# A change to a kernel

A Trainium2 kernel in raw Bass. Each change is traced through the code before it is run; then its result is given, and at the end why.

## The inputs

From the reference program:

~~~python
kernel_name = 'mk_decoder_preln_d2_seqx_r8_e20e03'
~~~

The reference program's inputs, by name, type and shape:

~~~text
x: float32 [64, 128, 128]
ctx_1024: float32 [64, 120, 128]
fside_BxS2_0: float32 [64, 120]
L0_attn_Wq: float32 [128, 128]
L0_attn_Wk: float32 [128, 128]
L0_attn_Wv: float32 [128, 128]
L0_attn_Wp: float32 [128, 128]
L0_attn_bp: float32 [128]
L0_xattn_Wq: float32 [128, 128]
L0_xattn_bq: float32 [128]
L0_xattn_Wk: float32 [128, 128]
L0_xattn_bk: float32 [128]
L0_xattn_Wv: float32 [128, 128]
L0_xattn_bv: float32 [128]
L0_xattn_Wo: float32 [128, 128]
L0_xattn_bo: float32 [128]
L0_ffn_Wm: float32 [128, 128]
L0_ffn_bm: float32 [128]
L0_ffn_expert_emb: float32 [16, 16]
L0_ffn_W1: float32 [16, 16, 64]
L0_ffn_b1: float32 [16, 64]
L0_ffn_W2: float32 [16, 64, 16]
L0_ffn_b2: float32 [16, 16]
L0_ffn_Wo: float32 [128, 128]
L0_ffn_bo: float32 [128]
L1_attn_wq: float32 [128, 128]
L1_attn_bq: float32 [128]
L1_attn_wk: float32 [128, 128]
L1_attn_bk: float32 [128]
L1_attn_wv: float32 [128, 128]
L1_attn_bv: float32 [128]
L1_attn_wo: float32 [128, 128]
L1_attn_bo: float32 [128]
L1_attn_rot_cos: float32 [512, 4]
L1_attn_rot_sin: float32 [512, 4]
L1_xattn_in_proj_weight: float32 [384, 128]
L1_xattn_in_proj_bias: float32 [384]
L1_xattn_out_proj_weight: float32 [128, 128]
L1_xattn_out_proj_bias: float32 [128]
L1_ffn_norm_scale: float32 [128]
L1_ffn_w_router: float32 [8, 128]
L1_ffn_w_up: float32 [8, 512, 128]
L1_ffn_w_down: float32 [8, 128, 256]
~~~

## The kernel

This version passes the check below. Parts that the changes do not touch are left out, as marked.

~~~python
import math
from contextlib import ExitStack
import concourse.bass as bass
from concourse import mybir
F32, F32R = mybir.dt.float32, mybir.dt.float32r
ACT = mybir.ActivationFunctionType
ALU = mybir.AluOpType
AX = mybir.AxisListType
BATCH, SEQ, EMB, CTX = 64, 128, 128, 120
HEADS, HD = 16, 8
G = 2
class Step:
    def __init__(self, i, off):
        self.i, self.off, self.static, self.ring = i, off, isinstance(i, int), off % 2
    def back(self, n):
        return Step(self.i, self.off - n)
    def count(self, per_step, plus):
        return self.i * (2 * per_step) + (self.off * per_step + plus)
# ... lines 19 to 24 left out
def need(eng, sem, value):
    if not isinstance(value, int) or value > 0:
        eng.wait_ge(sem, value)
# ... lines 28 to 41 left out
def attention_phase(nc, kind, tag, x_sb, const, stacks, dram):
    cross = kind in ("cross", "weighted")
    linear, scrambled, weighted = kind == "linear", kind == "scrambled", kind == "weighted"
# ... lines 45 to 52 left out
    if scrambled:
# ... lines 54 to 56 left out
    n_max, n_sp, n_pool, n_shift = (4, 8, 4, 4) if scrambled else (5, 8, 7, 1)
    ctx = ExitStack()
    with ctx:
        def sb(name, shape, dt=F32):
            return ctx.enter_context(nc.sbuf_tensor(f"{tag}_{name}", shape, dt))
        sem = Semaphores(nc, ctx, tag)
        def sem2(name):
            return [sem(f"{name}{r}") for r in range(2)]
# ... lines 65 to 76 left out
        else:
            negmax, negmaxT = sb("negmax", [128, 2, 16 * G]), sb("negmaxT", [16 if scrambled else 16 * G, 2, 16 * G * HD if scrambled else SEQ], F32R)
        if scrambled:
            vT, v_stack = sb("vT", [128, 2, qn]), sb("v_stack", [32, 4 * qn])
            k_placed, q_placed, v_placed = sb("k_placed", [128, 2, 4 * qn], F32R), sb("q_placed", [32, 2, 4 * qn], F32R), sb("v_placed", [32, 2, 4 * qn])
# ... lines 82 to 88 left out
        banks = [ctx.enter_context(nc.psum_tensor(f"{tag}_bank{n}", [128, 512], F32)) for n in range(8)]
        misc, score_ps, scoreT_ps, out_ps, den_ps = banks[0:2], banks[2:4], banks[4:6], banks[6], banks[7]
        passed = {eng.engine: sem(f"passed_{name}") for name, eng in (("dve", nc.vector), ("pool", nc.gpsimd), ("pe", nc.tensor), ("sp", nc.sync))}
        weights_in, stats_done, mv_done = sem("weights_in"), sem("stats_done"), sem("mv_done")
        logvar_done, rstd_done, xn_done, x_biased = sem("logvar_done"), sem("rstd_done"), sem("xn_done"), sem("x_biased")
        xnT_mm, q_mm, k_mm, v_mm = sem("xnT_mm"), sem("q_mm"), sem("k_mm"), sem("v_mm")
        lnT_ready, vraw_ready, v_ready = sem("lnT_ready"), sem("vraw_ready"), sem("v_ready")
        qhi_ready, qlo_ready, khi_ready, klo_ready = sem("qhi_ready"), sem("qlo_ready"), sem("khi_ready"), sem("klo_ready")
        stack_sp, stack_pool = sem2("stack_sp"), sem2("stack_pool")
        scoresT_mm, probs_ready, values_mm = sem("scoresT_mm"), sem("probs_ready"), sem("values_mm")
        logden_ready, recip_ready, attended_ready = sem("logden_ready"), sem("recip_ready"), sem("attended_ready")
        y_mm, y_added = sem("y_mm"), sem("y_added")
        if cross:
            ctx_loaded, ctxT_mm, ctxT_ready = sem2("ctx_loaded"), sem("ctxT_mm"), sem("ctxT_ready")
        if linear:
            feat_act, feat_done = sem("feat_act"), sem("feat_done")
        else:
            max_in, shift_in = sem2("max_in"), sem2("shift_in")
            scores_mm, max_done, maxT_mm, maxT_ready = sem("scores_mm"), sem("max_done"), sem("maxT_mm"), sem("maxT_ready")
        if scrambled:
            max_spread_done, queries_made = sem("max_spread_done"), sem("queries_made")
            vT_ready, vback_mm, v_in = sem("vT_ready"), sem("vback_mm"), sem2("v_in")
            k_in, k_in_pool, q_in = sem2("k_in"), sem2("k_in_pool"), sem2("q_in")
            q_grouped, k_grouped, v_grouped = sem("q_grouped"), sem("k_grouped"), sem("v_grouped")
            rope_in, rope_mul, rope_add, rope_done = sem("rope_in"), sem("rope_mul"), sem("rope_add"), sem("rope_done")
        def head(tile, g, b, n):
            return tile[:, (g * G + b) * n:(g * G + b + 1) * n]
        def heads4(tile, g, b, n):
            if scrambled:
# ... lines 118 to 120 left out
        def rows_of(parts, r, part, j):
            return raw_words(parts[:, r, part, 64 * j:64 * j + 64] if scrambled else parts[32 * j:32 * j + 32, r, part, :])
# ... lines 123 to 127 left out
        def live(s):
            return not s.static or 0 <= s.off < steps_n
# ... lines 130 to 140 left out
        def pass_waits(eng):
            eng.sem_inc(passed[eng.engine], 1)
        with nc.Block() as block:
            @block.sync
            def _(sp):
                sp.dma_start(raw[:, 0, :] if scrambled else wq[:], dram["wq"]).then_inc(weights_in, 16)
                sp.dma_start(raw[:, 1, :] if scrambled else wk[:], dram["wk"]).then_inc(weights_in, 16)
# ... lines 148 to 150 left out
                if scrambled:
# ... lines 152 to 163 left out
                def load_ctx(s):
                    need(sp, ctxT_mm, s.count(1, -1))
                    pass_waits(sp)
# ... lines 167 to 170 left out
                def place_maxima(C):
                    sp.wait_ge(maxT_ready, C.count(1, 1))
                    pass_waits(sp)
                    need(sp, scoresT_mm, C.back(1).count(8, 0))
                    pass_waits(sp)
                    if scrambled:
# ... lines 177 to 181 left out
                def place_q(B):
                    r = B.ring
                    need(sp, scoresT_mm, B.back(1).count(8, 0))
                    pass_waits(sp)
# ... lines 186 to 190 left out
                    if scrambled:
# ... lines 192 to 194 left out
                def place_for_maxima(t):
                    r = t.ring
                    need(sp, scores_mm, t.back(1).count(8, 0))
                    pass_waits(sp)
                    sp.wait_ge(qhi_ready, t.count(1, 1))
                    if scrambled:
# ... lines 201 to 211 left out
                        place_q(t.back(1))
                    if cross and live(t.back(-1)):
                        load_ctx(t.back(-1))
                    if not linear and live(t):
                        place_for_maxima(t)
                run_steps(sp, step)
            @block.gpsimd
            def _(pool):
                pool.wait_ge(weights_in, 16 * n_weights)
                def step(t):
                    if not live(t):
                        return
                    r = t.ring
                    pool.wait_ge(xn_done, t.count(1, 1))
                    pool.tensor_tensor(x_sb[:, t.ds(G), :], x_sb[:, t.ds(G), :],
                                       bo[:].unsqueeze(1).broadcast_to([128, G, EMB]), ALU.add).then_inc(x_biased, 1)
                    need(pool, scoresT_mm, t.back(1).count(8, 0))
                    pool.wait_ge(khi_ready, t.count(1, 1))
                    pool.wait_ge(klo_ready, t.count(1, 1))
                    pass_waits(pool)
                    for rep, part in ((0, 0), (1, 1), (2, 0)):
                        if not scrambled:
                            pool.dma_start(raw_words(k_stack[r][32 * rep:32 * rep + 32, :4 * kn]), raw_words(k_parts[:, r, part, :])).then_inc(stack_pool[r], 16)
                        elif rep:
                            for j in range(4):
                                at = 32 * rep + 8 * j
                                pool.dma_start(raw_words(k_placed[at:at + 8, r, :]), rows_of(k_parts, r, part, j)).then_inc(k_in_pool[r], 16)
                    pool.wait_ge(qlo_ready, t.count(1, 1))
                    pass_waits(pool)
                    for j in range(4):
                        pool.dma_start(raw_words(q_blocks[r][64 + 8 * j:72 + 8 * j, j, :]), rows_of(q_parts, r, 1, j)).then_inc(stack_pool[r], 16)
                    if not scrambled:
                        pool.wait_ge(vraw_ready, t.count(1, 1))
                        need(pool, values_mm, t.back(1).count(8, 0))
                        pass_waits(pool)
                        if weighted:
                            a = const["abundance"][:keys, t.ds(G)].unsqueeze(2)
                            pool.tensor_tensor(v_sb[:keys, r], v_raw[:keys, r], a.broadcast_to([keys, G, EMB]), ALU.mult)
                            pool.tensor_tensor(den_w[:keys, r], const["ones"][:keys, 0:32].unsqueeze(1).broadcast_to([keys, G, 32]),
                                               a.broadcast_to([keys, G, 32]), ALU.mult).then_inc(v_ready, 1)
                        else:
                            pool.tensor_copy(v_sb[:keys, r], v_raw[:keys, r]).then_inc(v_ready, 1)
                run_steps(pool, step)
            @block.scalar
            def _(act):
                act.preload_act_table_set("natural_log_exp_and_others")
                act.wait_ge(weights_in, 16 * n_weights)
                if scrambled:
# ... lines 260 to 280 left out
                def high_parts(t):
                    r = t.ring
                    for w, (mm, hi, parts, bias, n) in enumerate(((q_mm, qhi_ready, q_parts, bq, qn), (k_mm, khi_ready, k_parts, bk, kn))):
                        src = misc[(pos["q"] + w) % 2][:, 0:n]
                        if linear:
                            act.wait_ge(feat_done, t.count(2, w + 1))
                            src = feat[:, r, w, 2, :]
                        else:
                            act.wait_ge(mm, t.count(1, 1))
                        need(act, stack_sp[r], t.half(16 * n_sp))
                        need(act, stack_pool[r], t.half(16 * n_pool))
                        if not linear:
                            need(act, max_in[r], t.half(16 * n_max))
                        if scrambled:
                            need(act, q_in[r], t.half(16 * 4))
                            need(act, k_in[r], t.half(16 * 4))
                            need(act, k_in_pool[r], t.half(16 * 8))
                        act.activation(parts[:, r, 0, :], src, ACT.Identity, bias=const["zero"][:] if linear else bias[:]).then_inc(hi, 1)
                def place_values(t):
                    act.wait_ge(vT_ready, t.count(1, 1))
                    need(act, v_grouped, t.count(1, -1))
                    for j in range(4):
                        act.dma_start(v_placed[8 * j:8 * j + 8, t.ring, :], vT[:, t.ring, 64 * j:64 * j + 64]).then_inc(v_in[t.ring], 16)
                def group_q(t):
                    act.wait_ge(q_in[t.ring], t.half(16 * 4, 1))
                    need(act, scores_mm, t.back(1).count(8, 0))
                    act.activation(grouped(q_hi[t.ring][0:32, :]), placed(q_placed[:, t.ring, :]), ACT.Copy).then_inc(q_grouped, 1)
                rstd_of(Step(0, 0))
                def step(t):
                    C = t.back(2)
                    r = t.ring
                    if not linear and live(C):
                        act.wait_ge(maxT_mm, C.count(1, 1))
                        need(act, shift_in[C.ring], C.half(16 * n_shift))
                        act.activation(negmaxT[:, C.ring, :], misc[0][0:negmaxT.shape[0], 0:negmaxT.shape[2]], ACT.Copy).then_inc(maxT_ready, 1)
                    if live(t):
                        if cross:
                            act.wait_ge(ctxT_mm, t.count(1, 1))
                            need(act, v_mm, t.count(1, -1))
                            act.activation(ctxT[:, r, :], misc[pos["ctxT"] % 2][:, 0:kn], ACT.Copy).then_inc(ctxT_ready, 1)
# ... lines 321 to 323 left out
                        if scrambled:
                            for b in range(G):
                                act.activation(lnT[:, r, :].rearrange("p (j g b r) -> p b g j r", j=4, g=4, b=G)[:, b],
                                               bank[:, b * SEQ:(b + 1) * SEQ].rearrange("p (g j r) -> p g j r", g=4, j=4), ACT.Copy).then_inc(lnT_ready, 1)
                        else:
                            act.activation(lnT[:, r, :], bank[:, 0:qn], ACT.Copy).then_inc(lnT_ready, G)
                    for slot in range(SLOTS):
                        n = slot - 2
                        if not linear and live(C) and n >= 0:
                            act.wait_ge(scoresT_mm, C.count(8, n + 1))
                            need(act, values_mm, C.count(8, n - 7))
                            act.activation(probs[:keys, n, :], scoreT_ps[n % 2][:keys, :], ACT.Exp, scale=scale).then_inc(probs_ready, 1)
                        if slot == 3 and linear and live(t):
                            features(t)
                        if slot == (4 if linear else 3) and live(t):
                            high_parts(t)
                        if slot == 3 and live(t.back(3)):
                            recip_of(t.back(3), 1)
                        if slot == 6 and scrambled and live(t):
                            place_values(t)
                        if slot == 6 and live(t.back(-1)):
                            rstd_of(t.back(-1))
                        if slot == 8 and live(C):
                            recip_of(C, 0)
                        if slot == 9 and scrambled and live(t):
                            group_q(t)
                run_steps(act, step)
            @block.vector
            def _(dve):
                dve.wait_ge(weights_in, 16 * n_weights)
                if scrambled:
                    ident = const["ident"][:]
                    dve.tensor_reduce(out=query_f[:], in_=ident.rearrange("p (f r) -> p f r", r=8), axis=AX.X, op=ALU.max).then_inc(queries_made, 1)
                    dve.tensor_reduce(out=query_r[:], in_=ident.rearrange("p (f r) -> p r f", r=8), axis=AX.X, op=ALU.max).then_inc(queries_made, 1)
                    dve.wait_ge(rope_in, 32)
                    turns = 0
                    for src, rows in ((raw, 128), (raw_b, 1)):
# ... lines 361 to 377 left out
                def stats_of(s):
# ... lines 379 to 381 left out
                    pass_waits(dve)
                    for b in range(G):
                        last = dve.bn_aggr(mv[:, s.ring, b, :], stats[:, s.ring, b, :])
                    last.then_inc(mv_done, 1)
                def normalise(s):
# ... lines 387 to 389 left out
                    for b in range(G):
                        last = dve.tensor_scalar(xn[:, s.ring, b, :], row_block(s, b), mv[:, s.ring, b, 0:1], rstd[:, s.ring, b:b + 1],
                                                 ALU.subtract, ALU.mult)
                    last.then_inc(xn_done, 1)
                def add_y(s, b):
                    dve.wait_ge(y_mm, s.count(2, b + 1))
                    dve.wait_ge(x_biased, s.count(1, 1))
                    dve.tensor_tensor(row_block(s, b), misc[pos[f"y{b}"] % 2][:, 0:EMB], row_block(s, b), ALU.add).then_inc(y_added, 1)
                def attend(s, b):
                    dve.wait_ge(recip_ready, s.count(2, b + 1))
                    need(dve, y_mm, s.count(2, b - 1))
                    def view(tile, order):
                        return tile.rearrange(f"p (j {order}) -> p j f r", j=4, f=16) if scrambled else tile
# ... lines 403 to 420 left out
                def take_values(t):
# ... lines 422 to 424 left out
                    if scrambled:
                        need(dve, v_in[r], t.half(16 * 4))
                        dve.tensor_scalar(vT[:, r, :], bank[:, 0:qn], bv[:, 0:1], None, ALU.add).then_inc(vT_ready, 1)
# ... lines 428 to 434 left out
                def group_values(B):
                    dve.wait_ge(v_in[B.ring], B.half(16 * 4, 1))
                    need(dve, vback_mm, B.count(1, 0))
                    dve.tensor_copy(grouped(v_stack[:]), placed(v_placed[:, B.ring, :])).then_inc(v_grouped, 1)
                def group_keys(B):
                    dve.wait_ge(k_in[B.ring], B.half(16 * 4, 1))
                    dve.wait_ge(k_in_pool[B.ring], B.half(16 * 8, 1))
                    need(dve, scoresT_mm, B.back(1).count(8, 0))
                    dve.tensor_copy(grouped(k_stack[B.ring][0:96, :]), placed(k_placed[0:96, B.ring, :])).then_inc(k_grouped, 1)
# ... lines 444 to 461 left out
                def mask(C, n):
                    dve.wait_ge(scoresT_mm, C.count(8, n + 1))
# ... lines 464 to 466 left out
                def step(t):
                    B, C, D = t.back(1), t.back(2), t.back(3)
                    for slot in range(SLOTS):
# ... lines 470 to 475 left out
                        if slot == 1 and scrambled and live(B):
# ... lines 477 to 489 left out
                        if slot == 7 and scrambled and live(B):
# ... lines 491 to 493 left out
                        if slot == 7 and scrambled and live(B):
# ... lines 495 to 502 left out
            def _(pe):
                pe.wait_ge(weights_in, 16 * n_weights)
                if scrambled:
                    pe.wait_ge(rope_done, 1)
                rows = 96 if linear else 97
                def used(name, s):
                    if name in ("q", "k") and linear:
                        return feat_act, s.count(2, 1 + (name == "k"))
                    return {
# ... lines 512 to 514 left out
                        "v": lambda: (vT_ready if scrambled else vraw_ready, s.count(1, 1)),
                        "vback": lambda: (v_ready, s.count(1, 1)),
                        "y1": lambda: (y_added, s.count(2, 2)), "y0": lambda: (y_added, s.count(2, 1)),
# ... lines 518 to 531 left out
                def project_out(s, b, t):
                    pe.wait_ge(attended_ready, s.count(2, b + 1))
                    take_bank(f"y{b}", t)
                    for j in range(4):
                        last = pe.matmul(misc[pos[f"y{b}"] % 2][:, 0:EMB], attended[:, b, j * SEQ:(j + 1) * SEQ], wo[:, j, :], start=(j == 0), stop=(j == 3))
                    last.then_inc(y_mm, 1)
                def transpose_maxima(C, t):
                    take_bank("maxT", t)
                    if scrambled:
# ... lines 541 to 546 left out
                def transpose_inputs(t):
                    r = t.ring
                    if cross:
                        pe.wait_ge(ctx_loaded[r], t.half(16, 1))
                        take_bank("ctxT", t)
                        for b in range(G):
                            last = pe.transpose(misc[pos["ctxT"] % 2][:, b * CTX:(b + 1) * CTX], ctx_in[:CTX, r, b, :], const["ident"][:CTX, :CTX])
                        last.then_inc(ctxT_mm, 1)
                    pe.wait_ge(xn_done, t.count(1, 1))
                    take_bank("xnT", t)
                    for b in range(G):
                        last = pe.transpose(misc[pos["xnT"] % 2][:, b * SEQ:(b + 1) * SEQ], xn[:, r, b, :], const["ident"][:])
                    last.then_inc(xnT_mm, 1)
# ... lines 560 to 568 left out
                def project_v(t):
# ... lines 570 to 573 left out
                    if scrambled:
                        pe.matmul(bank[:, 0:qn], wv[:], lnT[:, r, :], start=True, stop=True).then_inc(v_mm, 1)
                    else:
                        for b in range(G):
                            last = pe.matmul(bank[:keys, b * EMB:(b + 1) * EMB], source[:, r, b * keys:(b + 1) * keys], wv[:], start=True, stop=True)
                        last.then_inc(v_mm, 1)
                def transpose_values(B, t):
                    pe.wait_ge(v_grouped, B.count(1, 1))
                    take_bank("vback", t)
                    pass_waits(pe)
                    for b in range(G):
                        for g in range(4):
                            at = b * EMB + 32 * g
                            last = pe.transpose(misc[pos["vback"] % 2][:, at:at + 32], head(v_stack[:], g, b, SEQ), const["ident"][:32, :32])
                    last.then_inc(vback_mm, 1)
                def scores(B, n):
                    b, g = divmod(n, 4)
                    if n == 0:
                        pe.wait_ge(max_in[B.ring], B.half(16 * n_max, 1))
                        if scrambled:
# ... lines 594 to 597 left out
                def scores_transposed(C, n):
                    b, g = divmod(n, 4)
                    if n == 0:
# ... lines 601 to 604 left out
                        if scrambled:
                            pe.wait_ge(k_grouped, C.count(1, 1))
                    need(pe, probs_ready, C.count(8, n - 1))
                    pe.matmul(scoreT_ps[n % 2][:keys, :], head(k_stack[C.ring][0:rows], g, b, keys), heads4(q_blocks[C.ring][0:rows], g, b, SEQ),
                              start=True, stop=True).then_inc(scoresT_mm, 1)
# ... lines 610 to 622 left out
                def step(t):
                    B, C, D = t.back(1), t.back(2), t.back(3)
                    for slot in range(SLOTS):
# ... lines 626 to 641 left out
                        if slot == 6 and scrambled and live(B):
# ... lines 643 to 648 left out
GF = 4
TOK = GF * SEQ
class ExpertPhase:
    def __init__(self, nc, ctx, tag):
        self.nc, self.ctx, self.tag, self.steps_n = nc, ctx, tag, BATCH // GF
        self.sem = Semaphores(nc, ctx, tag)
    def sb(self, name, shape, dt=F32):
        return self.ctx.enter_context(self.nc.sbuf_tensor(f"{self.tag}_{name}", shape, dt))
    def live(self, s):
        return not s.static or 0 <= s.off < self.steps_n
# ... lines 659 to 667 left out
def experts_phase(nc, x_sb, const, ins):
    NH, NE, D, I = 8, 16, 16, 64
    with ExitStack() as ctx:
        ph = ExpertPhase(nc, ctx, "f0")
        sb, sem, live = ph.sb, ph.sem, ph.live
        wm, bm = sb("wm", [128, EMB]), sb("bm", [128, 1])
        emb = sb("emb", [128, NH * NE])
        w1_raw, w1_hi, w1 = sb("w1_raw", [96, NE * I]), sb("w1_hi", [96, NE * I], F32R), sb("w1", [96, NE * I], F32R)
        w2, b2 = sb("w2", [128, NE // 2, 32]), sb("b2", [128, 2])
        wo, bo = sb("wo", [128, EMB]), sb("bo", [128, EMB])
        spread = sb("spread", [128, 16, 128], F32R)
        gather = sb("gather", [128, 2, 32])
        rank = sb("rank", [128, NE])
        stats, mv = sb("stats", [128, 2, GF, 6]), sb("mv", [128, 2, GF, 2])
        logvar, rstd = sb("logvar", [128, 2, GF]), sb("rstd", [128, 2, GF])
        xn, lnT = sb("xn", [128, GF, EMB]), sb("lnT", [128, TOK])
        hT, h_parts = sb("hT", [128, TOK]), sb("h_parts", [128, 2, TOK], F32R)
        h_stack = [sb(f"h_stack{r}", [96, NH, TOK], F32R) for r in range(2)]
        top = sb("top", [128, 6, GF * NH])
        shifted, expd = sb("shifted", [128, TOK]), sb("expd", [128, TOK])
        first, second, keyed = sb("first", [128, TOK]), sb("second", [128, TOK]), sb("keyed", [128, TOK])
        chosen = sb("chosen", [128, TOK])
        wT = sb("wT", [128, 2, 2, TOK], F32R)
        act_out = sb("act_out", [128, 8, TOK])
        spread_sb = sb("spread_sb", [128, 2, TOK])
        prod = sb("prod", [128, 2, TOK])
        combT = sb("combT", [128, TOK])
        banks = [ctx.enter_context(nc.psum_tensor(f"f0_bank{n}", [128, 512], F32)) for n in range(8)]
        hid_ps, exp_ps, spread_ps, comb_ps, misc = banks[0:3], banks[3:5], banks[5], banks[6], banks[7]
        stack_free = sem("stack_free")
        stats_seen, loaded, zeroed, w1_split, prepared = sem("stats_seen"), sem("loaded"), sem("zeroed"), sem("w1_split"), sem("prepared")
        stats_done, mv_done, logvar_done, rstd_done, xn_done, x_biased = (sem(n) for n in (
            "stats_done", "mv_done", "logvar_done", "rstd_done", "xn_done", "x_biased"))
        xnT_mm, lnT_ready, h_mm, hT_ready, hhi_ready, hlo_ready = (sem(n) for n in (
            "xnT_mm", "lnT_ready", "h_mm", "hT_ready", "hhi_ready", "hlo_ready"))
        stacked = [sem(f"stacked{r}") for r in range(2)]
        logits_mm, shifted_ready, expd_ready, route_seq, first_ready, sum_ready = (sem(n) for n in (
            "logits_mm", "shifted_ready", "expd_ready", "route_seq", "first_ready", "sum_ready"))
        second_ready, pool_seq, chosen_ready, wT_mm, whi_ready, wT_ready = (sem(n) for n in (
            "second_ready", "pool_seq", "chosen_ready", "wT_mm", "whi_ready", "wT_ready"))
        hid_mm, act_ready, exp_mm, spread_mm, spread_ready, prod_ready, comb_mm, comb_ready, y_mm, y_added = (sem(n) for n in (
            "hid_mm", "act_ready", "exp_mm", "spread_mm", "spread_ready", "prod_ready", "comb_mm", "comb_ready", "y_mm", "y_added"))
        sums_done = sem("sums_done")
        N_LOADS = 18
        def act_out_of(s, n):
            return act_out[:, n % 8, :]
        def grp(ap):
            return ap.rearrange("p (q e) -> p q e", e=NE)
        def per_head(n):
            return top[:, n, :].unsqueeze(2).broadcast_to([128, GF * NH, NE])
        def blk(s, k):
            return (s, k) if k >= 0 else (s.back(1), k + 16)
        with nc.Block() as block:
            @block.sync
            def _(sp):
                for dst, name in ((wm, "wm"), (bm, "bm"), (emb, "emb"), (w2, "w2"), (b2, "b2"), (wo, "wo"), (gather, "gather")):
                    sp.dma_start(dst[:], ins[f"f0_{name}"]).then_inc(loaded, 16)
                sp.dma_start(bo[:], ins["f0_bo"].broadcast_to([128, EMB])).then_inc(loaded, 16)
                sp.dma_start(rank[:], ins["f0_rank"].broadcast_to([128, NE])).then_inc(loaded, 16)
# ... lines 727 to 729 left out
                for row in (D, 64 + D):
                    sp.dma_start(w1_raw[row:row + 1, :], ins["f0_b1"]).then_inc(loaded, 16)
                    for r in range(2):
                        sp.dma_start(raw_words(h_stack[r][row:row + 1, :, :]), const["ones"][0:NH * TOK // 128, :]).then_inc(loaded, 16)
                def step(t):
                    if live(t):
                        need(sp, hid_mm, t.back(1).count(64, 0))
                        sp.sem_inc(stack_free, 1)
                        sp.wait_ge(hlo_ready, t.count(1, 1))
                        for rep, part in enumerate((0, 1, 0)):
                            sp.dma_start(raw_words(h_stack[t.ring][32 * rep:32 * rep + D, :, :]), raw_words(h_parts[:, part, :])) \
# ... lines 741 to 766 left out
            def _(act):
# ... lines 768 to 775 left out
                def step(t):
                    M = t.back(1)
                    for k in range(16):
# ... lines 779 to 794 left out
                        if live(t) and k == 15:
                            act.wait_ge(wT_mm, t.count(1, 1))
                            act.activation(wT[:, t.ring, 0, :], misc[:], ACT.Copy).then_inc(whi_ready, 1)
                        if live(M):
                            for p in range(4):
                                n = 4 * k + p
                                act.wait_ge(hid_mm, M.count(64, n + 1))
                                need(act, exp_mm, M.count(64, n - 7))
                                act.activation(act_out_of(M, n), hid_ps[n % 3][:], ACT.Gelu).then_inc(act_ready, 1)
                ph.run_steps(act, step)
            @block.vector
            def _(dve):
                dve.wait_ge(prepared, 1)
                dve.tensor_copy(spread[:].rearrange("p a (e o) -> p (a e) o", o=16), const["ident"][:].unsqueeze(2).broadcast_to([128, 128, 16]))
# ... lines 809 to 814 left out
                def stats_of(s):
# ... lines 816 to 819 left out
                    for b in range(GF):
                        last = dve.bn_aggr(mv[:, s.ring, b, :], stats[:, s.ring, b, :])
                    last.then_inc(mv_done, 1)
                def normalise(s):
                    dve.wait_ge(rstd_done, s.count(1, 1))
                    dve.wait_ge(mv_done, s.count(1, 1))
                    need(dve, xnT_mm, s.count(1, 0))
                    for b in range(GF):
                        last = dve.tensor_scalar(xn[:, b, :], row_block(s, b), mv[:, s.ring, b, 0:1], rstd[:, s.ring, b:b + 1], ALU.subtract, ALU.mult)
                    last.then_inc(xn_done, 1)
                stats_of(Step(0, 0))
                normalise(Step(0, 0))
                SEQ_N = 9
                def link(ins_, s, n):
                    ins_.then_inc(route_seq, 1)
                    dve.wait_ge(route_seq, s.count(SEQ_N, n))
                def weigh(s, k):
                    dve.wait_ge(exp_mm, s.count(64, 4 * k + 4))
                    dve.wait_ge(spread_ready, s.count(16, k + 1))
                    need(dve, comb_mm, s.count(16, k - 1))
                    dve.scalar_tensor_tensor(out=prod[:, k % 2, :], in0=exp_ps[k % 2][:], scalar=b2[:, k % 2:k % 2 + 1], in1=spread_sb[:, k % 2, :],
                                             op0=ALU.add, op1=ALU.mult).then_inc(prod_ready, 1)
                def route(t, k):
                    ranks = rank[:].unsqueeze(1).broadcast_to([128, GF * NH, NE])
                    if k == 6:
                        dve.wait_ge(logits_mm, t.count(1, 1))
                        need(dve, pool_seq, t.count(3, 0))
                        link(dve.tensor_reduce(out=top[:, 0, :], in_=grp(misc[:]), axis=AX.X, op=ALU.max), t, 1)
                        dve.tensor_tensor(grp(shifted[:]), grp(misc[:]), per_head(0), ALU.subtract).then_inc(shifted_ready, 1)
                    if k == 7:
                        dve.wait_ge(shifted_ready, t.count(1, 1))
                        link(dve.scalar_tensor_tensor(out=grp(keyed[:]), in0=grp(shifted[:]), scalar=0.0, in1=ranks, op0=ALU.is_equal, op1=ALU.mult), t, 2)
                        link(dve.tensor_reduce(out=top[:, 3, :], in_=grp(keyed[:]), axis=AX.X, op=ALU.max), t, 3)
                    if k == 8:
                        link(dve.tensor_tensor(grp(first[:]), grp(keyed[:]), per_head(3), ALU.is_equal), t, 4)
                    if k == 9:
                        dve.wait_ge(expd_ready, t.count(1, 1))
                        link(dve.scalar_tensor_tensor(out=shifted[:], in0=first[:], scalar=-3.0e38, in1=shifted[:], op0=ALU.mult, op1=ALU.add), t, 5)
                        link(dve.tensor_reduce(out=top[:, 4, :], in_=grp(shifted[:]), axis=AX.X, op=ALU.max), t, 6)
                    if k == 10:
                        link(dve.tensor_tensor(grp(second[:]), grp(shifted[:]), per_head(4), ALU.is_equal), t, 7)
                        link(dve.tensor_tensor(grp(keyed[:]), grp(second[:]), ranks, ALU.mult), t, 8)
                    if k == 11:
                        link(dve.tensor_reduce(out=top[:, 5, :], in_=grp(keyed[:]), axis=AX.X, op=ALU.max), t, 9)
                        dve.tensor_tensor(grp(second[:]), grp(keyed[:]), per_head(5), ALU.is_equal).then_inc(second_ready, 1)
                    if k == 12:
                        dve.tensor_reduce(out=top[:, 1, :], in_=grp(expd[:]), axis=AX.X, op=ALU.add).then_inc(sums_done, 1)
                        dve.wait_ge(sums_done, t.count(1, 1))
                        dve.reciprocal(top[:, 2, :], top[:, 1, :]).then_inc(sum_ready, 1)
                def step(t):
                    M, O = t.back(1), t.back(2)
                    for k in range(16):
                        if live(M):
                            dve.wait_ge(spread_mm, M.count(16, k + 1))
                            need(dve, prod_ready, M.count(16, k - 1))
                            dve.tensor_copy(spread_sb[:, k % 2, :], spread_ps[:]).then_inc(spread_ready, 1)
                        s, kb = blk(M, k - 1)
                        if live(s):
                            weigh(s, kb)
                        if k == 2 and live(O):
                            dve.wait_ge(comb_mm, O.count(16, 16))
                            need(dve, y_mm, O.count(1, 0))
                            dve.tensor_copy(combT[:], comb_ps[:]).then_inc(comb_ready, 1)
                        if k == 0 and live(t.back(-1)):
                            stats_of(t.back(-1))
                        if k == 4 and live(t):
                            dve.wait_ge(hhi_ready, t.count(1, 1))
                            dve.wait_ge(hT_ready, t.count(1, 1))
                            need(dve, stacked[t.back(1).ring], (t.back(1).half(48, 1)) if not t.static or t.off > 0 else 0)
                            dve.tensor_tensor(h_parts[:, 1, :], hT[:], h_parts[:, 0, :], ALU.subtract).then_inc(hlo_ready, 1)
                        if live(t) and 6 <= k <= 12:
                            route(t, k)
                        if k == 8 and live(O):
                            dve.wait_ge(y_mm, O.count(1, 1))
                            dve.wait_ge(x_biased, O.count(1, 1))
                            xs = x_sb[:, O.ds(GF), :].rearrange("p b e -> p (b e)")
                            dve.tensor_tensor(xs, misc[:], xs, ALU.add).then_inc(y_added, 1)
                        if k == 13 and live(t.back(-1)):
                            normalise(t.back(-1))
                        if k == 15 and live(t):
                            dve.wait_ge(whi_ready, t.count(1, 1))
                            dve.tensor_tensor(wT[:, t.ring, 1, :], misc[:], wT[:, t.ring, 0, :], ALU.subtract).then_inc(wT_ready, 1)
                ph.run_steps(dve, step)
            @block.tensor
            def _(pe):
                pe.wait_ge(prepared, 2)
                def first_layer(s, n):
                    need(pe, act_ready, s.count(64, (0, -2, -1)[n] if n < 3 else n - 2))
                    pe.matmul(hid_ps[n % 3][:], w1[:, 128 * (n % 8):128 * (n % 8) + 128], h_stack[s.ring][:, n // 8, :],
                              start=True, stop=True).then_inc(hid_mm, 1)
                def second_layer(s, k):
                    pe.wait_ge(act_ready, s.count(64, 4 * k + 4))
                    need(pe, prod_ready, s.count(16, k - 1))
                    for q in range(4):
                        n = 4 * k + q
                        pe.matmul(exp_ps[k % 2][32 * q:32 * q + 32, :], w2[:, n % 8, :], act_out_of(s, n), start=True, stop=True,
                                  tile_position=(0, 32 * q)).then_inc(exp_mm, 1)
                def combine(s, k):
                    j = k // 2
                    pe.wait_ge(prod_ready, s.count(16, k + 1))
                    if k == 0:
                        need(pe, comb_ready, s.count(1, 0))
                    q = j // 2
                    pe.matmul(comb_ps[32 * q:32 * q + 32, :], gather[:, j % 2, :], prod[:, k % 2, :], start=(k % 4 == 0), stop=(k % 4 == 3),
                              tile_position=(0, 32 * q)).then_inc(comb_mm, 1)
                def step(t):
                    M, O = t.back(1), t.back(2)
                    for k in range(16):
                        if k == 1 and live(t):
                            pe.wait_ge(xn_done, t.count(1, 1))
                            need(pe, wT_ready, t.count(1, 0))
                            for b in range(GF):
                                last = pe.transpose(misc[:, b * SEQ:(b + 1) * SEQ], xn[:, b, :], const["ident"][:])
                            last.then_inc(xnT_mm, 1)
# ... lines 934 to 936 left out
                        if k == 5 and live(t):
                            pe.wait_ge(hT_ready, t.count(1, 1))
                            for b in range(GF):
                                last = pe.matmul(misc[:, b * SEQ:(b + 1) * SEQ], hT[:, b * SEQ:(b + 1) * SEQ], emb[:], start=True, stop=True)
                            last.then_inc(logits_mm, 1)
                        if k == 7 and live(O):
                            pe.wait_ge(comb_ready, O.count(1, 1))
                            if live(t):
                                pe.wait_ge(shifted_ready, t.count(1, 1))
                            elif t.static:
                                need(pe, wT_ready, ph.steps_n)
                            need(pe, y_added, O.count(1, 0))
                            for b in range(GF):
                                last = pe.matmul(misc[:, b * EMB:(b + 1) * EMB], combT[:, b * SEQ:(b + 1) * SEQ], wo[:], start=True, stop=True)
                            last.then_inc(y_mm, 1)
                        if k == 14 and live(t):
                            pe.wait_ge(pool_seq, t.count(3, 3))
                            pe.wait_ge(shifted_ready, t.count(1, 1))
                            if live(O):
                                need(pe, y_added, O.count(1, 1))
                            for b in range(GF):
                                last = pe.transpose(misc[:, b * SEQ:(b + 1) * SEQ], chosen[:, b * SEQ:(b + 1) * SEQ], const["ident"][:])
                            last.then_inc(wT_mm, 1)
                        if live(M):
                            if k == 0:
                                pe.wait_ge(stacked[M.ring], M.half(48, 1))
                                pe.wait_ge(wT_ready, M.count(1, 1))
                            first_layer(M, 4 * k)
                            first_layer(M, 4 * k + 1)
                            need(pe, spread_ready, M.count(16, k))
                            for part in range(2):
                                last = pe.matmul(spread_ps[:], spread[:, k, :], wT[:, M.ring, part, :], start=(part == 0), stop=(part == 1))
                            last.then_inc(spread_mm, 1)
                            first_layer(M, 4 * k + 2)
                        s, kb = blk(M, k - 1)
                        if live(s):
                            second_layer(s, kb)
                        if live(M):
                            first_layer(M, 4 * k + 3)
                        s, kb = blk(M, k - 2)
                        if live(s):
                            combine(s, kb)
                ph.run_steps(pe, step)
def mixture_phase(nc, x_sb, const, ins):
    NE, HID = 8, 256
    with ExitStack() as ctx:
        ph = ExpertPhase(nc, ctx, "f1")
        sb, sem, live = ph.sb, ph.sem, ph.live
        w_raw, w_hi, w_lo = sb("w_raw", [128, NE * 2 * HID]), sb("w_hi", [128, NE * 2 * HID], F32R), sb("w_lo", [128, NE * 2 * HID], F32R)
        wd, wr, norm_scale = sb("wd", [128, NE, 2, EMB]), sb("wr", [128, NE]), sb("norm_scale", [128, 1])
        rank = sb("rank", [128, NE])
        eps_both = sb("eps_both", [128, 1])
        stats, mv = sb("stats", [128, 2, GF, 6]), sb("mv", [128, 2, GF, 2])
        logvar, rstd = sb("logvar", [128, 2, 2, GF]), sb("rstd", [128, 2, 2, GF])
        xn, xr = sb("xn", [128, GF, EMB]), sb("xr", [128, GF, EMB])
        xT, x_hi, x_lo = sb("xT", [128, TOK]), sb("x_hi", [128, 2, TOK], F32R), sb("x_lo", [128, 2, TOK], F32R)
        shifted, keyed = (sb(n, [128, GF * NE]) for n in ("shifted", "keyed"))
        first, second, chosen = (sb(n, [128, GF * NE]) for n in ("first", "second", "chosen"))
        weights = sb("weights", [128, 2, GF * NE])
        top = sb("top", [128, 7, GF])
        silu, h = sb("silu", [128, 2, TOK]), sb("h", [128, 4, TOK])
        banks = [ctx.enter_context(nc.psum_tensor(f"f1_bank{n}", [128, 512], F32)) for n in range(7)]
        gate_ps, u_ps, y_ps, misc = banks[0:2], banks[2:4], banks[4:6], banks[6]
        stats_seen, loaded, prepared, w_split, rest_seq = sem("stats_seen"), sem("loaded"), sem("prepared"), sem("w_split"), sem("rest_seq")
        stats_done, mv_done, logvar_done, rstd_done, xn_done, xr_done, skip_added = (sem(n) for n in (
            "stats_done", "mv_done", "logvar_done", "rstd_done", "xn_done", "xr_done", "skip_added"))
        xr_transposed, xT_ready, xhi_ready, xlo_ready, logits_mm, route_seq, second_exp, weights_ready = (sem(n) for n in (
            "xr_transposed", "xT_ready", "xhi_ready", "xlo_ready", "logits_mm", "route_seq", "second_exp", "weights_ready"))
        gate_mm, u_mm, silu_ready, h_ready, down_mm, y_added = (sem(n) for n in (
            "gate_mm", "u_mm", "silu_ready", "h_ready", "down_mm", "y_added"))
# ... lines 1007 to 1010 left out
        with nc.Block() as block:
# ... lines 1012 to 1061 left out
            def _(dve):
# ... lines 1063 to 1068 left out
                def stats_of(s):
# ... lines 1070 to 1073 left out
                    for b in range(GF):
                        last = dve.bn_aggr(mv[:, s.ring, b, :], stats[:, s.ring, b, :])
                    last.then_inc(mv_done, 1)
                def normalise(s):
# ... lines 1078 to 1081 left out
                    for dst, which, done in ((xr, 1, xr_done), (xn, 0, xn_done)):
                        for b in range(GF):
                            last = dve.tensor_scalar(dst[:, b, :], row_block(s, b), mv[:, s.ring, b, 0:1], rstd[:, s.ring, which, b:b + 1],
                                                     ALU.subtract, ALU.mult)
                        last.then_inc(done, 1)
# ... lines 1087 to 1118 left out
                def mix(s, e):
# ... lines 1120 to 1123 left out
                    else:
                        dve.wait_ge(y_added, s.count(NE, e))
                    for b in range(GF):
                        last = dve.scalar_tensor_tensor(out=row_block(s, b), in0=y_ps[e % 2][:, b * EMB:(b + 1) * EMB],
                                                        scalar=weights[:, s.ring, b * NE + e:b * NE + e + 1], in1=row_block(s, b),
                                                        op0=ALU.mult, op1=ALU.add)
                    last.then_inc(y_added, 1)
# ... lines 1131 to 1158 left out
            def _(pe):
# ... lines 1160 to 1165 left out
                def down(s, e):
                    pe.wait_ge(h_ready, s.count(16, 2 * e + 2))
                    need(pe, y_added, s.count(NE, e - 1))
                    for b in range(GF):
                        for c in range(2):
                            last = pe.matmul(y_ps[e % 2][:, b * EMB:(b + 1) * EMB], h[:, 2 * (e % 2) + c, b * SEQ:(b + 1) * SEQ], wd[:, e, c, :],
                                             start=(c == 0), stop=(c == 1))
                    last.then_inc(down_mm, 1)
                def step(t):
                    M = t.back(1)
                    for k in range(NE):
                        if k == 0 and live(t):
                            pe.wait_ge(xr_done, t.count(1, 1))
                            need(pe, route_seq, t.count(8, 0))
                            for b in range(GF):
                                last = pe.transpose(misc[:, b * SEQ:(b + 1) * SEQ], xr[:, b, :], const["ident"][:])
                            last.then_inc(xr_transposed, 1)
                        if k == 2 and live(t):
                            pe.wait_ge(xT_ready, t.count(1, 1))
                            pe.wait_ge(xhi_ready, t.count(1, 1))
                            for b in range(GF):
                                last = pe.matmul(misc[:, b * NE:(b + 1) * NE], xT[:, b * SEQ:(b + 1) * SEQ], wr[:], start=True, stop=True)
                            last.then_inc(logits_mm, 1)
# ... lines 1189 to 1228 left out
def setup_constants(nc, ctx, ins):
    def sb(name, shape, dt=F32):
        return ctx.enter_context(nc.sbuf_tensor(name, shape, dt))
# ... lines 1232 to 1236 left out
    with nc.Block() as block:
        @block.sync
        def _(sp):
            for part in range(4):
                n = BATCH // 4
                sp.dma_start(x_sb[:, part * n:(part + 1) * n, :], ins["x"][part * n:(part + 1) * n].rearrange("b s e -> s b e")).then_inc(loaded, 16)
# ... lines 1243 to 1258 left out
def setup_stacks(nc, ctx, tag):
    def sb(name, shape):
        return ctx.enter_context(nc.sbuf_tensor(f"{tag}_{name}", shape, F32R))
# ... lines 1262 to 1283 left out
def decoder(nc, ins, out, phases=ALL_PHASES):
    with ExitStack() as ctx:
# ... lines 1286 to 1296 left out
        attention_pair("stacks1", (("scrambled", "a1"), ("weighted", "c1")))
# ... lines 1298 to 1300 left out
        with nc.Block() as block:
            @block.sync
            def _(sp):
                for part in range(4):
                    n = BATCH // 4
                    sp.dma_start(out[part * n:(part + 1) * n].rearrange("b s e -> s b e"), x_sb[:, part * n:(part + 1) * n, :]).then_inc(stored, 16)
                sp.wait_ge(stored, 64)
def layouts(a):
# ... lines 1309 to 1313 left out
    def masked_out(wT):
        out = np.zeros((128, 4, 128), np.float32)
        for h in range(16):
            out[8 * h:8 * h + 8, h % 4] = wT[8 * h:8 * h + 8]
# ... lines 1318 to 1350 left out
~~~

## The check

Each version is built for the chip and then run in the instruction-level simulator with its race detector on. The run must end, and the outputs must be finite and agree with the reference within bounds. A version can fail by a data race, a semaphore race, a deadlock, NaN or inf, wrong values, a read of memory that it has not written, or a refusal by the build. The simulator fills memory that was never written with NaN and refuses most reads of bytes that still belong to an earlier tile.

## Change 1, to the kernel above

~~~diff
--- before.py
+++ after.py
@@ -689,7 +689,6 @@
         chosen = sb("chosen", [128, TOK])
         wT = sb("wT", [128, 2, 2, TOK], F32R)
         act_out = sb("act_out", [128, 8, TOK])
-        spread_sb = sb("spread_sb", [128, 2, TOK])
         prod = sb("prod", [128, 2, TOK])
         combT = sb("combT", [128, TOK])
         banks = [ctx.enter_context(nc.psum_tensor(f"f0_bank{n}", [128, 512], F32)) for n in range(8)]
@@ -705,8 +704,8 @@
             "logits_mm", "shifted_ready", "expd_ready", "route_seq", "first_ready", "sum_ready"))
         second_ready, pool_seq, chosen_ready, wT_mm, whi_ready, wT_ready = (sem(n) for n in (
             "second_ready", "pool_seq", "chosen_ready", "wT_mm", "whi_ready", "wT_ready"))
-        hid_mm, act_ready, exp_mm, spread_mm, spread_ready, prod_ready, comb_mm, comb_ready, y_mm, y_added = (sem(n) for n in (
-            "hid_mm", "act_ready", "exp_mm", "spread_mm", "spread_ready", "prod_ready", "comb_mm", "comb_ready", "y_mm", "y_added"))
+        hid_mm, act_ready, exp_mm, spread_mm, prod_ready, comb_mm, comb_ready, y_mm, y_added = (sem(n) for n in (
+            "hid_mm", "act_ready", "exp_mm", "spread_mm", "prod_ready", "comb_mm", "comb_ready", "y_mm", "y_added"))
         sums_done = sem("sums_done")
         N_LOADS = 18
         def act_out_of(s, n):
@@ -835,9 +834,9 @@
                     dve.wait_ge(route_seq, s.count(SEQ_N, n))
                 def weigh(s, k):
                     dve.wait_ge(exp_mm, s.count(64, 4 * k + 4))
-                    dve.wait_ge(spread_ready, s.count(16, k + 1))
+                    dve.wait_ge(spread_mm, s.count(16, k + 1))
                     need(dve, comb_mm, s.count(16, k - 1))
-                    dve.scalar_tensor_tensor(out=prod[:, k % 2, :], in0=exp_ps[k % 2][:], scalar=b2[:, k % 2:k % 2 + 1], in1=spread_sb[:, k % 2, :],
+                    dve.scalar_tensor_tensor(out=prod[:, k % 2, :], in0=exp_ps[k % 2][:], scalar=b2[:, k % 2:k % 2 + 1], in1=spread_ps[:],
                                              op0=ALU.add, op1=ALU.mult).then_inc(prod_ready, 1)
                 def route(t, k):
                     ranks = rank[:].unsqueeze(1).broadcast_to([128, GF * NH, NE])
@@ -869,10 +868,6 @@
                 def step(t):
                     M, O = t.back(1), t.back(2)
                     for k in range(16):
-                        if live(M):
-                            dve.wait_ge(spread_mm, M.count(16, k + 1))
-                            need(dve, prod_ready, M.count(16, k - 1))
-                            dve.tensor_copy(spread_sb[:, k % 2, :], spread_ps[:]).then_inc(spread_ready, 1)
                         s, kb = blk(M, k - 1)
                         if live(s):
                             weigh(s, kb)
@@ -914,6 +909,13 @@
                         n = 4 * k + q
                         pe.matmul(exp_ps[k % 2][32 * q:32 * q + 32, :], w2[:, n % 8, :], act_out_of(s, n), start=True, stop=True,
                                   tile_position=(0, 32 * q)).then_inc(exp_mm, 1)
+                def spread_weights(s, k):
+                    if k == 0:
+                        pe.wait_ge(wT_ready, s.count(1, 1))
+                    need(pe, prod_ready, s.count(16, k))
+                    for part in range(2):
+                        last = pe.matmul(spread_ps[:], spread[:, k, :], wT[:, s.ring, part, :], start=(part == 0), stop=(part == 1))
+                    last.then_inc(spread_mm, 1)
                 def combine(s, k):
                     j = k // 2
                     pe.wait_ge(prod_ready, s.count(16, k + 1))
@@ -960,17 +962,15 @@
                         if live(M):
                             if k == 0:
                                 pe.wait_ge(stacked[M.ring], M.half(48, 1))
-                                pe.wait_ge(wT_ready, M.count(1, 1))
-                            first_layer(M, 4 * k)
+                                first_layer(M, 4 * k)
                             first_layer(M, 4 * k + 1)
-                            need(pe, spread_ready, M.count(16, k))
-                            for part in range(2):
-                                last = pe.matmul(spread_ps[:], spread[:, k, :], wT[:, M.ring, part, :], start=(part == 0), stop=(part == 1))
-                            last.then_inc(spread_mm, 1)
-                            first_layer(M, 4 * k + 2)
                         s, kb = blk(M, k - 1)
                         if live(s):
                             second_layer(s, kb)
+                        if live(M):
+                            first_layer(M, 4 * k + 2)
+                        if live(s):
+                            spread_weights(s, kb)
                         if live(M):
                             first_layer(M, 4 * k + 3)
                         s, kb = blk(M, k - 2)
~~~

### Trace

1. The diff, hunk by hunk.
   - The SBUF tensor `spread_sb`, [128, 2, 512] fp32, is removed.
   - The semaphore `spread_ready` is removed.
   - `weigh` now waits on `spread_mm` and takes `in1=spread_ps[:]` (PSUM bank 5) beside `in0=exp_ps[k % 2][:]` (banks 3 and 4).
   - The DVE copy of `spread_ps` to `spread_sb`, with its two waits, is removed from `step`.
   - The PE gains `spread_weights(s, k)`, with waits on `wT_ready` and `prod_ready`, writing bank 5 and incrementing `spread_mm`.
   - In the PE loop, `first_layer(M, 4 * k)` is indented under `if k == 0`. The inline spread matmuls go, `first_layer(M, 4 * k + 2)` moves after `second_layer`, and `spread_weights(s, kb)` follows it.

2. Removed names: do any printed uses of `spread_sb` or `spread_ready` survive? Their uses in `weigh`, the copy and the PE `need` are all edited. Some lines of the phase are left out and cannot be searched; no printed use remains.

3. New operand of `weigh`: `scalar_tensor_tensor` on VectorE with `in0` from bank 3 or 4 and `in1` from bank 5. The Trainium skill's PSUM page says that a VectorE instruction may take at most one tensor input from PSUM, and that with two the second is read as zeros and no error is reported. The pointer scalar `b2` does not count, but these two are both tensors. In chip terms `prod` becomes (exp + b2) * 0, finite and wrong. Whether the builder rejects the instruction is not shown. This is a real fault, whose form is either wrong values or a refusal.

4. Ordering of bank 5. For kb = 0 the PE waits `wT_ready >= s + 1`, then `need(prod_ready, 16s + 0)`, so every weigh of the previous step has finished reading. Block 1 needs `prod_ready >= 16s + 1`, that is, weigh 0 done. The reader waits `spread_mm >= 16s + k + 1`, incremented on the last of the two matmuls. The skill says that matmuls complete in program order. Writer and reader alternate, so no collision is found here. Block 15 is issued in the next step's k = 0, from `wT[:, s.ring]`; the next token group writes the other ring slot. That closes the spread ordering.

5. Does the later `wT_ready` wait open anything at `misc`? At k = 1 the transpose into `misc` keeps its own `need(pe, wT_ready, t.count(1, 0))`. The moved wait is not what guards it.

6. Count of first-layer blocks issued by the PE. Before, each k issued n = 4k, 4k+1, 4k+2, 4k+3, which is 64 a step. After, k = 0 issues 0, 1, 2, 3. For k = 1 the lines are `first_layer(M, 4 * k + 1)`, `first_layer(M, 4 * k + 2)` and `first_layer(M, 4 * k + 3)`, giving 5, 6, 7. Is block 4 issued anywhere, for example as 4k+4 at the end of k = 0? The final lines of the hunk go from `first_layer(M, 4 * k + 3)` to `s, kb = blk(M, k - 2)`, and the unchanged text after is `combine(s, kb)` followed by `ph.run_steps(pe, step)`. No such call exists. Blocks 4, 8, ..., 60 are never issued, so a step makes 4 + 15 * 3 = 49 increments of `hid_mm`, not 64.

7. Consumers still count 64. ACT has `act.wait_ge(hid_mm, M.count(64, n + 1))` for every n = 4k + p, and increments `act_ready` once each. The PE's `first_layer` has `need(pe, act_ready, s.count(64, ... n - 2))` for n >= 3. First live M has count base 0:
   - k = 0: n = 0..3 issued; `hid_mm` reaches 4. n = 3 needs `act_ready >= 1`. ACT reaches `act_ready` = 4.
   - k = 1: n = 5 needs 3; `hid_mm` = 5. ACT's n = 4 is satisfied by this wrong increment and reads `hid_ps[1]`, still block 1. `second_layer(0)` needs 4. n = 6 needs 4, n = 7 needs 5; `hid_mm` = 7.
   - k = 2: n = 9 needs 7, and ACT can reach 7. `hid_mm` = 8. `second_layer(1)` needs `act_ready >= 8`, reachable. n = 10 needs 8, n = 11 needs 9; `hid_mm` = 10.
   - k = 3: n = 13 needs `act_ready >= 11`. ACT's eleventh activation, n = 10, needs `hid_mm >= 11`, but only 10 increments have been issued, and the next is n = 13 itself.

8. Could any other engine raise `hid_mm` or `act_ready`? In the printed lines `hid_mm` is incremented only in `first_layer` and `act_ready` only in the Gelu loop. Both queues stand in program order at these waits. PE waits for ACT and ACT waits for PE: a cycle on every schedule.

9. Does the run meet something earlier, in k = 0 to 2? ACT's n = 4 reads bank 1 while the PE's next writer of that bank, n = 7, needs `act_ready >= 5`. ACT's n = 7 reads bank 1 after the n = 9 increment, and n = 10, which rewrites bank 1, needs 8. ACT's n = 8 reads bank 2; n = 11 needs 9. No bank race precedes the stall. `act_out` slot use is held by `exp_mm >= n - 7`: n = 9 needs 2, n = 10 needs 3. The second layer for kb = 0 has already supplied 4.

10. A check on the other waits along the path: weigh 0 gets `exp_mm >= 4` and `spread_mm >= 1` during k = 1, so `prod_ready` reaches 1. `spread_weights` for kb = 1 needs 1, and `combine` for block 0 at k = 2 needs 1. Nothing stops sooner than k = 3 in the printed lines.

11. Weighing: the missing blocks 4k leave `hid_mm` short and stop PE and ACT in the first live first-layer pass, certain on any schedule once the kernel runs. The two-PSUM operand would give wrong values only after a run that ends, or would come first only if the builder refuses it, which the page's report of a silent read does not suggest. The forecast is a hang.

Verdict before the run: it deadlocks (chance of passing: 2 in 100).

### Result

The version was refused by the build.

~~~text
AssertionError: scalar_tensor_tensor: in0 and in1 cannot both be in PSUM; an instruction reads at most one non-scalar input from PSUM (copy one to SBUF first)
  line 897, in _: ph.run_steps(dve, step)
  line 662, in run_steps: body(Step(0, t))
  line 873, in step: weigh(s, kb)
  line 839, in weigh: dve.scalar_tensor_tensor(out=prod[:, k % 2, :], in0=exp_ps[k % 2][:], scalar=b2[:, k % 2:k % 2 + 1], in1=spread_ps[:],
~~~

## Trying a fix

Step 3 found it: line 839's in0 is `exp_ps[k % 2]`, its in1 `spread_ps`, the two PSUM inputs refused. Splitting add and multiply keeps `spread_sb` removed, with semaphore `biased` between them. Steps 6 and 7's missing blocks 4, 8, ..., 60 are issued as `4 * k + 4`.

~~~diff
--- before.py
+++ after.py
@@ -707,5 +707,5 @@
         hid_mm, act_ready, exp_mm, spread_mm, prod_ready, comb_mm, comb_ready, y_mm, y_added = (sem(n) for n in (
             "hid_mm", "act_ready", "exp_mm", "spread_mm", "prod_ready", "comb_mm", "comb_ready", "y_mm", "y_added"))
-        sums_done = sem("sums_done")
+        sums_done, biased = sem("sums_done"), sem("biased")
         N_LOADS = 18
         def act_out_of(s, n):
@@ -837,6 +837,7 @@
                     dve.wait_ge(spread_mm, s.count(16, k + 1))
                     need(dve, comb_mm, s.count(16, k - 1))
-                    dve.scalar_tensor_tensor(out=prod[:, k % 2, :], in0=exp_ps[k % 2][:], scalar=b2[:, k % 2:k % 2 + 1], in1=spread_ps[:],
-                                             op0=ALU.add, op1=ALU.mult).then_inc(prod_ready, 1)
+                    dve.tensor_scalar(prod[:, k % 2, :], exp_ps[k % 2][:], b2[:, k % 2:k % 2 + 1], None, ALU.add).then_inc(biased, 1)
+                    dve.wait_ge(biased, s.count(16, k + 1))
+                    dve.tensor_tensor(prod[:, k % 2, :], prod[:, k % 2, :], spread_ps[:], ALU.mult).then_inc(prod_ready, 1)
                 def route(t, k):
                     ranks = rank[:].unsqueeze(1).broadcast_to([128, GF * NH, NE])
@@ -974,4 +975,6 @@
                         if live(M):
                             first_layer(M, 4 * k + 3)
+                            if k < 15:
+                                first_layer(M, 4 * k + 4)
                         s, kb = blk(M, k - 2)
                         if live(s):
~~~

Each Vector instruction in `weigh` now reads one PSUM tensor, and `biased` orders the write of `prod` before its reuse. `prod_ready` still follows both PSUM reads. `hid_mm` again gains 4 + 15 * 4 = 64 - the last slot adds only 3, the first 5. Block 4k + 4 needs `act_ready` 4k + 2, which ACT can reach. The remaining risk is a wait in a left-out line; a pass is likely. Chance of passing: 88 in 100.

The patched version passed the check.

The pass confirms that one PSUM tensor per instruction is accepted and that the patched version runs to its end with right values; it was not run on a chip. The patch cures the fault and keeps `spread_sb` removed. It gives up the fused add and multiply, adding a wait on `biased`. No run tested the split of add and multiply without the `4 * k + 4` hunk, so the foreseen deadlock was never observed.

## Why change 1 failed

The Trainium skill's PSUM page allows a VectorE instruction at most one tensor input from PSUM, pointer scalars not counted, and the builder holds the kernel to that limit. No wait or schedule plays a part in the refusal. Before the change, `dve.tensor_copy` moved the spread weights to SBUF first, so only the expert outputs came from PSUM.

On a chip. The build refuses this version, so no program exists and nothing reaches a chip.

The trace in hindsight. Step 3 found the operand pair and the limit, then left open whether the builder objects. Step 11 went wrong: it held that the page's report of a silent read "does not suggest" a refusal. That report concerns execution and does not settle what the builder does, and the check names a refusal by the build among the ways a version fails. A refusal comes while the program is built, before any semaphore can stall, so the hang could not be met first.

The second fault recounts correctly in steps 6 and 7, but no run reached it. The patched version issues the missing blocks one slot early, at the end of each slot but the last.

Step 4 closed `wT` too loosely. Block 15 at k = 0 belongs to `t.back(2)`, which shares its ring slot with `t`; the rewrite is held by `wT_mm`, raised by PE's later transposes at k = 14.

To carry over. When a change drops a PSUM-to-SBUF copy and feeds the bank straight to a two-tensor VectorE instruction, check which memory the other tensor input is in. An operand breach found there is to be ranked as a possible build refusal ahead of any run-time stall.
